# A change to a kernel

A Trainium2 kernel in raw Bass. Each change is traced through the code before it is run; then its result is given, and at the end why.

## The inputs

From the reference program:

~~~python
kernel_name = 'mk_adj_preln_d4_adj_r2_e38b14'
~~~

The reference program's inputs, by name, type and shape:

~~~text
x: float32 [64, 128, 384]
adj: float32 [64, 128, 128]
L0_gnn_Wq: float32 [384, 384]
L0_gnn_Wk: float32 [384, 384]
L0_gnn_Wv: float32 [384, 384]
L0_gnn_bv: float32 [384]
L0_gnn_Wo: float32 [384, 384]
L0_gnn_bo: float32 [384]
L1_gnn_W_left: float32 [384, 384]
L1_gnn_b_left: float32 [384]
L1_gnn_W_self: float32 [384, 384]
L1_gnn_b_self: float32 [384]
L1_gnn_W_right: float32 [384, 384]
L1_gnn_b_right: float32 [384]
L1_gnn_gamma: float32 [384]
L1_gnn_beta: float32 [384]
L2_gnn_Wl: float32 [2, 384, 384]
L2_gnn_bl: float32 [2, 384]
L2_gnn_Ws: float32 [2, 384, 384]
L2_gnn_bs: float32 [2, 384]
L2_gnn_Wr: float32 [2, 384, 384]
L2_gnn_br: float32 [2, 384]
L2_gnn_ln_w: float32 [2, 384]
L2_gnn_ln_b: float32 [2, 384]
L3_gnn_Wq: float32 [384, 384]
L3_gnn_Wk: float32 [384, 384]
L3_gnn_Wv: float32 [384, 384]
L3_gnn_bv: float32 [384]
L3_gnn_Wo: float32 [384, 384]
L3_gnn_bo: float32 [384]
~~~

## The kernel

This version passes the check below. Parts that the changes do not touch are left out, as marked.

~~~python
from contextlib import ExitStack
import concourse.bass as bass
from concourse import mybir
F32 = mybir.dt.float32
F32R = mybir.dt.float32r
ALU = mybir.AluOpType
ACT = mybir.ActivationFunctionType
AX = mybir.AxisListType
GRAPHS, NODES, FEATURES, HEADS = 64, 128, 384, 12
HEAD = FEATURES // HEADS
CHUNKS = FEATURES // 128
PER_CHUNK = HEADS // CHUNKS
GROUP = 4
GROUPS = GRAPHS // GROUP
SCORES = HEADS
BANKS_PER_GROUP = GROUP * CHUNKS
SCALE = float(FEATURES) ** -0.5
EPS_IN, EPS_OUT, EPS_SUM = 1e-5, 1e-12, 1e-10
BIAS_TIMES = {"attention0": 2.0, "attention3": 1.0}
PASSES = ("attention0", "convolution1", "convolution2a", "convolution2b", "attention3")
WEIGHTS, VECTORS = 4, 5
def build(nc, x_in, adj_in, consts_in, weights_in, vectors_in, out):
    x1 = nc.dram_tensor("x_after_0", [GRAPHS, NODES, FEATURES], F32, kind="Internal").ap()
    x2 = nc.dram_tensor("x_after_1", [GRAPHS, NODES, FEATURES], F32, kind="Internal").ap()
    h2 = nc.dram_tensor("h_inside_2", [GRAPHS, NODES, FEATURES], F32, kind="Internal").ap()
    x3 = nc.dram_tensor("x_after_2", [GRAPHS, NODES, FEATURES], F32, kind="Internal").ap()
    source = (x_in, x1, x2, h2, x3)
    residual = (x_in, x1, None, x2, x3)
    target = (x1, x2, h2, x3, out)
    with ExitStack() as ctx:
        def sb(name, shape, dtype=F32):
            return ctx.enter_context(nc.sbuf_tensor(name, shape, dtype))
        def sem(name):
            return ctx.enter_context(nc.semaphore(name))
# ... lines 35 to 42 left out
        vectors = sb("vectors", [128, 2, VECTORS, FEATURES])
# ... lines 44 to 46 left out
        ys = sb("ys", [128, GROUP, FEATURES])
# ... lines 48 to 71 left out
        left, right, own, normed = (scratch[:, k * FEATURES:(k + 1) * FEATURES] for k in range(4))
# ... lines 73 to 91 left out
        bank = [ctx.enter_context(nc.psum_tensor(f"bank{i}", [128, 512], F32)) for i in range(8)]
# ... lines 93 to 99 left out
        pass_done = sem("pass_done")
        weights_rounded, weights_split = sem("weights_rounded"), sem("weights_split")
        x_loaded, h_made = sem("x_loaded"), sem("h_made")
# ... lines 103 to 116 left out
        c_h_loaded = [sem(f"c_h_loaded{b}") for b in range(GROUP)]
        c_adj_loaded = [sem(f"c_adj_loaded{b}") for b in range(GROUP)]
        c_res_loaded = [sem(f"c_res_loaded{b}") for b in range(GROUP)]
        c_y_stored = [sem(f"c_y_stored{b}") for b in range(GROUP)]
        gT_made, gT_kept, gT_rounded = sem("gT_made"), sem("gT_kept"), sem("gT_rounded")
        gT_split, u_made = sem("gT_split"), sem("u_made")
        left_made, left_kept = sem("left_made"), sem("left_kept")
        right_made, right_kept = sem("right_made"), sem("right_kept")
        own_made, own_copied, own_kept = sem("own_made"), sem("own_copied"), sem("own_kept")
# ... lines 126 to 132 left out
        o_normed, o_scaled, o_shifted, c_y_kept = (
            sem("o_normed"), sem("o_scaled"), sem("o_shifted"), sem("c_y_kept"))
        matrices = [len(ms) for ms in weights_in]
        def loads_of_weight(p, w):
            return 16 * sum(1 for count in matrices[:p + 1] if w < count)
        def splits_of_weight(p, w):
            return sum(matrices[:p]) + w + 1
        def flat(ap):
            return ap.rearrange("p a b -> p (a b)")
        def vector(p, v):
            return vectors[:, p % 2, v, :]
        def finish_pass(eng, p):
            eng.drain().then_inc(pass_done, 1)
            eng.wait_ge(pass_done, 5 * (p + 1))
        def first_group(p):
            return GROUPS if PASSES[p] == "attention3" else 0 if p == 0 else GROUPS * (p - 1)
        def is_attention(p):
            return PASSES[p].startswith("attention")
        def normalises(p):
            return PASSES[p] != "convolution2b"
        def normalised(p, n):
            return n - first_group(p) + GROUPS * sum(1 for q in range(p) if normalises(q))
        def next_normalised(p, n, last):
            if not last:
                return normalised(p, n + 1) if normalises(p) else None
            more = p + 1 < len(PASSES) and normalises(p + 1)
            return normalised(p + 1, first_group(p + 1)) if more else None
        def groups_of(eng, p, body):
            n0 = first_group(p)
            body(n0, 0, True, False)
            with eng.Fori(1, GROUPS - 1) as i:
                body(i + n0, i, False, False)
            body(n0 + GROUPS - 1, GROUPS - 1, False, True)
        block = ctx.enter_context(nc.Block())
        @block.sync
        def _(sp):
            def graphs(dram, i):
                return dram[bass.ts(i, GROUP)].rearrange("b n d -> n b d")
            def graph(dram, i, b):
                return dram[bass.ds(i * GROUP + b, 1)].rearrange("b n d -> (b n) d")
            def load_weight(p, w):
                sp.dma_start(weights[:, w], weights_in[p][w].rearrange("(c k) n -> k c n", k=128)
                             ).then_inc(weight_loaded[w], 16)
            def load_vectors(p):
                for v, vec in enumerate(vectors_in[p]):
                    sp.dma_start(vector(p, v), vec.partition_broadcast(128)).then_inc(vectors_loaded[p], 16)
            def load_next_params(p):
                if p + 1 < len(PASSES):
                    sp.wait_ge(weights_split, sum(matrices[:p + 1]))
                    for w in range(matrices[p + 1]):
                        load_weight(p + 1, w)
                    load_vectors(p + 1)
            def wait_stored(p, groups):
                stored = a_y_stored if is_attention(p) else c_y_stored
                for s in stored:
                    sp.wait_ge(s, 16 * (first_group(p) + groups))
# ... lines 189 to 194 left out
            def load_adj(i):
                sp.dma_start(adj[:], graphs(adj_in, i)).then_inc(a_adj_loaded, 16)
            def load_adj_of_graph(i, b):
                sp.dma_start(adj[:, b], graph(adj_in, i, b)).then_inc(c_adj_loaded[b], 16)
            def attention(p):
# ... lines 200 to 203 left out
                def store(n, i, half):
                    sp.wait_ge(a_y_kept, GROUP * n + 2 * half + 2)
                    sp.dma_start(pairs[half, :, i], ys[:, 2 * half:2 * half + 2]).then_inc(a_y_stored[half], 16)
                def body(n, i, first, last):
                    if next_normalised(p, n, last) is not None:
                        sp.wait_ge(x_held, 2 * n + 2)
                        load_x(p, i, last)
                    if not first:
                        store(n - 1, i - 1, 1)
                    if not last or p + 1 < len(PASSES):
                        sp.wait_ge(scores_kept, BANKS_PER_GROUP * n + BANKS_PER_GROUP)
                    if not last:
                        load_adj(i + 1)
                    elif p + 1 < len(PASSES):
                        for b in range(GROUP):
                            load_adj_of_graph(0, b)
                    store(n, i, 0)
                    if last:
                        store(n, i, 1)
                groups_of(sp, p, body)
            def convolution(p):
                if residual[p] is not None:
                    for b in range(GROUP):
                        sp.dma_start(res[:, b], graph(residual[p], 0, b)).then_inc(c_res_loaded[b], 16)
                load_next_params(p)
                wait_stored(p - 1, GROUPS)
                def store(i, b, count, more):
                    sp.wait_ge(c_y_kept, count)
                    sp.dma_start(graph(target[p], i, b), ys[:, b]).then_inc(c_y_stored[b], 16)
                    if more and residual[p] is not None:
                        sp.dma_start(res[:, b], graph(residual[p], i + 1, b)).then_inc(c_res_loaded[b], 16)
                def body(n, i, first, last):
                    following = next_normalised(p, n, last)
                    if following is not None:
                        sp.wait_ge(h_made, GROUP * following)
                        load_x(p, i, last)
                    for b in range(GROUP):
                        sp.wait_ge(e_adj_done, GROUP * n + b + 1)
                        if not last:
                            load_adj_of_graph(i + 1, b)
                        elif not is_attention(p + 1):
                            load_adj_of_graph(0, b)
                        elif b == GROUP - 1:
                            load_adj(0)
                        if not last and not normalises(p):
                            sp.wait_ge(gT_made, GROUP * n + b + 1)
                            sp.dma_start(hs[:, b], graph(source[p], i + 1, b)).then_inc(c_h_loaded[b], 16)
                        if last and not normalises(p + 1):
                            sp.wait_ge(gT_made, GROUP * n + b + 1)
                            sp.wait_ge(c_y_stored[b], 16 * (first_group(p) + 1))
                            sp.dma_start(hs[:, b], graph(source[p + 1], 0, b)).then_inc(c_h_loaded[b], 16)
                        if b > 0:
                            store(i, b - 1, GROUP * n + b, not last)
                        elif not first:
                            store(i - 1, GROUP - 1, GROUP * n, True)
                    if last:
                        store(i, GROUP - 1, GROUP * n + GROUP, False)
                groups_of(sp, p, body)
            sp.dma_start(xs[:], graphs(x_in, 0)).then_inc(x_loaded, 16)
            sp.dma_start(consts[:], consts_in).then_inc(consts_loaded, 16)
            for w in range(matrices[0]):
                load_weight(0, w)
                if w == 1:
                    load_adj(0)
            load_vectors(0)
            for p in range(len(PASSES)):
                (attention if is_attention(p) else convolution)(p)
                finish_pass(sp, p)
            wait_stored(len(PASSES) - 1, GROUPS)
        @block.tensor
        def _(pe):
            def product(to, left_high, left_low, right_high, right_low, c):
                pe.matmul(to, left_high, right_high, start=c == 0, stop=False)
                pe.matmul(to, left_high, right_low, start=False, stop=False)
                return pe.matmul(to, left_low, right_high, start=False, stop=c == CHUNKS - 1)
            def attention(p):
                WQ, WK, WV, WO = range(4)
                def transpose_h(n, c, first):
                    if c == 0:
                        pe.wait_ge(h_made, GROUP * normalised(p, n) + GROUP)
                    if c < 2 and not first:
                        pe.wait_ge(v_kept, GROUP * n - GROUP + 3 + c)
# ... lines 286 to 445 left out
            def convolution(p):
                WL, WR, WS = range(3)
                def project(n, b, w, to, kept, made, first):
                    if first and b == 0:
                        pe.wait_ge(weights_split, splits_of_weight(p, w))
                    pe.wait_ge(gT_split, GROUP * n + b + 1)
                    pe.wait_ge(kept, GROUP * n + b)
                    for c in range(CHUNKS):
                        mm = product(to[:, 0:FEATURES], gT_high[:, b % 2, c], gT_low[:, b % 2, c],
                                     weights_high[:, w, c], weights_low[:, w, c], c)
                    mm.then_inc(made, 1)
                def transpose_attn(n, b):
                    pe.wait_ge(attn_done, GROUP * n + b + 1)
                    pe.wait_ge(attnT_kept, GROUP * n + b)
                    pe.transpose(attnT_bank[:, 0:128], attn[:], ident).then_inc(attnT_made, 1)
                def transpose_g(n, b):
                    if normalises(p):
                        pe.wait_ge(h_made, GROUP * normalised(p, n) + b + 1)
                    else:
                        pe.wait_ge(c_h_loaded[b], 16 * (n - first_group(p)) + 16)
                    pe.wait_ge(gT_rounded, GROUP * n + b)
                    for c in range(CHUNKS):
                        mm = pe.transpose(gT_bank[:, c * 128:(c + 1) * 128], hs[:, b, c * 128:(c + 1) * 128], ident)
                    mm.then_inc(gT_made, 1)
                def gram(n, b):
                    pe.wait_ge(gT_kept, GROUP * n + b + 1)
                    pe.wait_ge(u_exp_done, GROUP * n + b)
                    for c in range(CHUNKS):
                        mm = pe.matmul(u_bank[:, 0:128], gT[:, b % 2, c], gT[:, b % 2, c],
                                       start=c == 0, stop=c == CHUNKS - 1)
                    mm.then_inc(u_made, 1)
                def mix(n, b):
                    pe.wait_ge(mix_kept, GROUP * n + b)
                    pe.wait_ge(attnT_kept, GROUP * n + b + 1)
                    pe.wait_ge(left_kept, GROUP * n + b + 1)
                    pe.matmul(mix_bank[:, 0:FEATURES], attn_leftT[:], left[:], start=True, stop=False)
                    pe.wait_ge(right_kept, GROUP * n + b + 1)
                    pe.matmul(mix_bank[:, 0:FEATURES], attn_rightT[:], right[:], start=False, stop=True
                              ).then_inc(mix_made, 1)
                def body(n, i, first, last):
                    for b in range(GROUP):
                        more = not (last and b == GROUP - 1)
                        n1, b1 = (n, b + 1) if b + 1 < GROUP else (n + 1, 0)
                        project(n, b, WL, left_bank, left_kept, left_made, first)
                        transpose_attn(n, b)
                        if more:
                            transpose_g(n1, b1)
                        project(n, b, WR, right_bank, right_kept, right_made, first)
                        if more:
                            gram(n1, b1)
                        project(n, b, WS, own_bank, own_copied, own_made, first)
                        mix(n, b)
                n0 = first_group(p)
                transpose_g(n0, 0)
                gram(n0, 0)
                groups_of(pe, p, body)
            pe.wait_ge(consts_loaded, 16)
            for p in range(len(PASSES)):
                (attention if is_attention(p) else convolution)(p)
                finish_pass(pe, p)
        @block.scalar
        def _(act):
            def normalise(number, b):
                if b == 0:
                    act.wait_ge(rstd_done, number + 1)
                act.activation(hs[:, b], xs[:, b], ACT.Relu, bias=shift[:, b:b + 1],
                               scale=rstd[:, b:b + 1]).then_inc(h_made, 1)
            def round_weight(p, w):
                act.wait_ge(weight_loaded[w], loads_of_weight(p, w))
                act.copy(flat(weights_high[:, w]), flat(weights[:, w])).then_inc(weights_rounded, 1)
            def attention(p):
                def round_hT(n, c):
                    act.wait_ge(hT_made, CHUNKS * n + c + 1)
                    act.copy(flat(hT_high[:, c]), proj_bank[c % 2][:, :]).then_inc(hT_rounded, 1)
                def keep_q(n, m):
                    act.wait_ge(q_made, CHUNKS * n + m + 1)
                    act.mul(flat(qT[:, m]), proj_bank[(m + 1) % 2][:, :], SCALE).then_inc(q_kept, 1)
# ... lines 523 to 528 left out
                def exponentials(n, b):
                    act.wait_ge(max_taken, GROUP * n + b + 1)
                    act.activation(probs[:, b], probs[:, b], ACT.Exp).then_inc(exp_done, 1)
                def keep_probsT(n, b, m):
                    t = CHUNKS * b + m
                    act.wait_ge(probsT_made, BANKS_PER_GROUP * n + t + 1)
                    act.copy(flat(probsT[:, m]), probsT_bank[t % 2][:, :]).then_inc(probsT_kept, 1)
                def round_headsT(n, b):
                    act.wait_ge(headsT_made, GROUP * n + b + 1)
                    act.copy(flat(headsT_high[:, b % 2]), headsT_bank[:, 0:FEATURES]).then_inc(headsT_rounded, 1)
# ... lines 539 to 543 left out
                def keep_all_probsT(n, b):
                    for m in range(CHUNKS):
                        keep_probsT(n, b, m)
                def body(n, i, first, last):
                    following = next_normalised(p, n, last)
                    if not first:
                        keep_all_probsT(n - 1, 2)
                    hold_x(n)
                    if not first:
                        round_headsT(n - 1, 2)
                    if not first:
                        keep_probsT(n - 1, 3, 0)
                        keep_probsT(n - 1, 3, 1)
                    exponentials(n, 0)
                    if not first:
                        keep_probsT(n - 1, 3, 2)
                    if not first:
                        round_headsT(n - 1, 3)
                    exponentials(n, 1)
                    keep_all_probsT(n, 0)
                    if following is not None:
                        normalise(following, 0)
                    round_headsT(n, 0)
                    keep_probsT(n, 1, 0)
                    keep_probsT(n, 1, 1)
                    if following is not None:
                        for b in (1, 2, 3):
                            normalise(following, b)
                    keep_probsT(n, 1, 2)
                    if not last:
                        for c in range(CHUNKS):
                            round_hT(n + 1, c)
                        round_headsT(n, 1)
                        keep_q(n + 1, 0)
                        exponentials(n, 2)
                        keep_q(n + 1, 1)
                        keep_q(n + 1, 2)
                        exponentials(n, 3)
                        keep_k(n + 1, 0)
                        keep_k(n + 1, 1)
                        keep_k(n + 1, 2)
                    else:
                        exponentials(n, 2)
                        round_headsT(n, 1)
                        exponentials(n, 3)
                        keep_all_probsT(n, 2)
                        round_headsT(n, 2)
                        keep_all_probsT(n, 3)
                        round_headsT(n, 3)
# ... lines 593 to 606 left out
            def convolution(p):
                def keep_gT(n, b):
                    act.wait_ge(gT_made, GROUP * n + b + 1)
                    act.copy(flat(gT[:, b % 2]), gT_bank[:, 0:FEATURES]).then_inc(gT_kept, 1)
                    act.copy(flat(gT_high[:, b % 2]), gT_bank[:, 0:FEATURES]).then_inc(gT_rounded, 1)
                def copy_own(n, b):
                    act.wait_ge(own_made, GROUP * n + b + 1)
                    act.wait_ge(mix_kept, GROUP * n + b)
                    act.copy(own[:], own_bank[:, 0:FEATURES]).then_inc(own_copied, 1)
                def exponentials(n, b):
                    act.wait_ge(u_max_found, GROUP * n + b + 1)
                    act.mul(neg_max_scaled[:], neg_max[:], SCALE).then_inc(u_max_scaled, 1)
                    act.wait_ge(u_max_scaled, GROUP * n + b + 1)
                    act.activation(e[:], u_bank[:, 0:128], ACT.Exp, bias=neg_max_scaled[:], scale=SCALE,
                                   accum_out=e_sum[:]).then_inc(u_exp_done, 1)
                def normalise_out(count, b):
                    act.wait_ge(o_rstd_done, count)
                    act.activation(normed[:], mixed[:, b % 2], ACT.Identity, bias=o_shift[:, b % 2:b % 2 + 1],
                                   scale=o_rstd[:, b % 2:b % 2 + 1]).then_inc(o_normed, 1)
                def body(n, i, first, last):
                    following = next_normalised(p, n, last)
                    for b in range(GROUP):
                        more = not (last and b == GROUP - 1)
                        n1, b1 = (n, b + 1) if b + 1 < GROUP else (n + 1, 0)
                        if more:
                            keep_gT(n1, b1)
                        if b > 0 or not first:
                            normalise_out(GROUP * n + b, (b - 1) % GROUP)
                        if more:
                            exponentials(n1, b1)
                        copy_own(n, b)
                        if b == 2 and following is not None:
                            for b2 in range(GROUP):
                                normalise(following, b2)
                    if last:
                        normalise_out(GROUP * n + GROUP, GROUP - 1)
                n0 = first_group(p)
                round_weight(p, 0)
                keep_gT(n0, 0)
                round_weight(p, 1)
                exponentials(n0, 0)
                round_weight(p, 2)
                groups_of(act, p, body)
            for b in range(GROUP):
                normalise(0, b)
            for p in range(len(PASSES)):
                (attention if is_attention(p) else convolution)(p)
                finish_pass(act, p)
        @block.gpsimd
        def _(pool):
            def reciprocal_deviation(n):
                pool.wait_ge(var_done, n + 1)
                pool.tensor_tensor(rstd[:], var_eps[:], minus_half[:], ALU.pow).then_inc(pow_done, 1)
                pool.wait_ge(pow_done, n + 1)
                pool.tensor_tensor(shift[:], neg_mean[:], rstd[:], ALU.mult).then_inc(rstd_done, 1)
            def attention(p):
                BV, BO = range(2)
                pool.wait_ge(vectors_loaded[p], 16 * len(vectors_in[p]))
                def keep_residual(n, b, first):
                    if not first:
                        pool.wait_ge(a_y_kept, GROUP * (n - 1) + b + 1)
                    if b < 2:
                        pool.wait_ge(x_loaded, 16 * normalised(p, n) + 16)
                        x_of = xs[:, b]
                    else:
# ... lines 672 to 684 left out
                def body(n, i, first, last):
                    for b in (0, 1):
                        keep_residual(n, b, first)
                    if not first:
                        normalise_probs(n - 1, 3)
                    take_max(n, 0)
                    take_max(n, 1)
                    normalise_probs(n, 0)
                    normalise_probs(n, 1)
                    following = next_normalised(p, n, last)
                    if following is not None:
                        reciprocal_deviation(following)
                    for b in (2, 3):
                        keep_residual(n, b, first)
                    take_max(n, 2)
                    take_max(n, 3)
                    normalise_probs(n, 2)
                    if last:
                        normalise_probs(n, 3)
                groups_of(pool, p, body)
            def convolution(p):
                BL, BR, BS, GAMMA, BETA = range(5)
                def add_own_bias(n, b):
                    pool.wait_ge(own_copied, GROUP * n + b + 1)
                    pool.tensor_tensor(own[:], own[:], vector(p, BS), ALU.add).then_inc(own_kept, 1)
                def split_gT(n, b):
                    pool.wait_ge(gT_rounded, GROUP * n + b + 1)
                    pool.tensor_tensor(flat(gT_low[:, b % 2]), flat(gT[:, b % 2]), flat(gT_high[:, b % 2]).bitcast(F32),
                                       ALU.subtract).then_inc(gT_split, 1)
                def out_deviation(count, b):
                    pool.wait_ge(o_var, count)
                    pool.tensor_tensor(o_rstd[:, b % 2:b % 2 + 1], o_var_eps[:], minus_half[:, 0:1], ALU.pow
                                       ).then_inc(o_pow, 1)
                    pool.wait_ge(o_pow, count)
                    pool.tensor_tensor(o_shift[:, b % 2:b % 2 + 1], o_neg_mean[:], o_rstd[:, b % 2:b % 2 + 1],
                                       ALU.mult).then_inc(o_rstd_done, 1)
                def scale_and_shift(count):
                    pool.wait_ge(o_normed, count)
                    pool.tensor_tensor(normed[:], normed[:], vector(p, GAMMA), ALU.mult).then_inc(o_scaled, 1)
                    pool.wait_ge(o_scaled, count)
                    pool.tensor_tensor(normed[:], normed[:], vector(p, BETA), ALU.add).then_inc(o_shifted, 1)
                def body(n, i, first, last):
                    following = next_normalised(p, n, last)
                    for b in range(GROUP):
                        n1, b1 = (n, b + 1) if b + 1 < GROUP else (n + 1, 0)
                        if b > 0 or not first:
                            out_deviation(GROUP * n + b, (b - 1) % GROUP)
                        if not (last and b == GROUP - 1):
                            split_gT(n1, b1)
                        if b > 0 or not first:
                            scale_and_shift(GROUP * n + b)
                        add_own_bias(n, b)
                        if b == 1 and following is not None:
                            reciprocal_deviation(following)
                    if last:
                        out_deviation(GROUP * n + GROUP, GROUP - 1)
                        scale_and_shift(GROUP * n + GROUP)
                split_gT(first_group(p), 0)
                pool.wait_ge(vectors_loaded[p], 16 * len(vectors_in[p]))
                groups_of(pool, p, body)
            pool.memset(minus_half[:], -0.5)
            pool.memset(kT[:], 0.0).then_inc(keys_zeroed, 1)
            pool.wait_ge(keys_zeroed, 1)
            reciprocal_deviation(0)
# ... lines 749 to 753 left out
        def _(dve):
            def wait_in_memset(sem_, value):
                dve.wait_ge(sem_, value)
                dve.memset(spare[:], 0.0)
            def split_weight(p, w):
                dve.wait_ge(weight_loaded[w], loads_of_weight(p, w))
                dve.wait_ge(weights_rounded, splits_of_weight(p, w))
                dve.tensor_tensor(flat(weights_low[:, w]), flat(weights[:, w]), flat(weights_high[:, w]).bitcast(F32),
                                  ALU.subtract).then_inc(weights_split, 1)
            def wait_stored_before(p, b):
                if is_attention(p) and p > 0:
                    dve.wait_ge(c_y_stored[b], 16 * (first_group(p - 1) + GROUPS))
                elif not is_attention(p) and is_attention(p - 1):
                    dve.wait_ge(a_y_stored[b // 2], 16 * (first_group(p - 1) + GROUPS))
            def moments_of(n):
                dve.wait_ge(x_loaded, 16 * n + 16)
                for b in range(GROUP):
                    ins = dve.bn_stats(stats[:, b], xs[:, b])
                ins.then_inc(bn_done, 1)
                wait_in_memset(bn_done, n + 1)
                for b in range(GROUP):
                    ins = dve.bn_aggr(moments[:, b], stats[:, b])
                ins.then_inc(mv_done, 1)
                dve.wait_ge(mv_done, n + 1)
                dve.tensor_scalar(neg_mean[:], moments[:, :, 0], -1.0, None, ALU.mult)
                dve.tensor_scalar(var_eps[:], moments[:, :, 1], EPS_IN, None, ALU.add).then_inc(var_done, 1)
            def attention(p):
                BV, BO = range(2)
                n0 = first_group(p)
                def split_hT(n, c):
                    dve.wait_ge(hT_rounded, CHUNKS * n + c + 1)
                    dve.tensor_tensor(flat(hT_low[:, c]), proj_bank[c % 2][:, :], flat(hT_high[:, c]).bitcast(F32),
                                      ALU.subtract).then_inc(hT_kept, 1)
# ... lines 787 to 793 left out
                def split_headsT(n, b):
                    dve.wait_ge(headsT_rounded, GROUP * n + b + 1)
                    dve.tensor_tensor(flat(headsT_low[:, b % 2]), headsT_bank[:, 0:FEATURES],
                                      flat(headsT_high[:, b % 2]).bitcast(F32), ALU.subtract).then_inc(headsT_kept, 1)
# ... lines 798 to 813 left out
                def find_max(n, b):
                    dve.wait_ge(scores_kept, BANKS_PER_GROUP * n + CHUNKS * b + CHUNKS)
                    dve.tensor_reduce(row_max[:, b], probs[:, b], AX.X, ALU.max).then_inc(max_found, 1)
                def find_abs(n, b):
                    dve.tensor_reduce(row_abs[:, b], probs[:, b], AX.X, ALU.max, apply_absolute_value=True
                                      ).then_inc(abs_found, 1)
# ... lines 820 to 827 left out
                def keep_y(n, b):
                    dve.wait_ge(a_y_stored[b // 2], 16 * n)
                    dve.wait_ge(res_made, GROUP * n + b + 1)
                    dve.wait_ge(y_made, GROUP * n + b + 1)
                    dve.tensor_tensor(ys[:, b], y_bank[:, 0:FEATURES], res[:, b], ALU.add).then_inc(a_y_kept, 1)
                def body(n, i, first, last):
                    for m in range(CHUNKS):
                        add_bias(n, 0, m)
                    if not first:
                        invert_sums(n - 1, 3)
                    keep_v(n, 0)
                    find_max(n, 0)
                    find_abs(n, 0)
                    keep_v(n, 1)
                    if not first:
                        split_headsT(n - 1, 2)
                    for m in range(CHUNKS):
                        add_bias(n, 1, m)
                    find_max(n, 1)
                    find_abs(n, 1)
                    invert_sums(n, 0)
                    if not first:
                        keep_y(n - 1, 2)
                        split_headsT(n - 1, 3)
                    add_bias(n, 2, 0)
                    keep_v(n, 2)
                    add_bias(n, 2, 1)
                    keep_v(n, 3)
                    invert_sums(n, 1)
                    add_bias(n, 2, 2)
                    if not first:
                        keep_y(n - 1, 3)
                    following = next_normalised(p, n, last)
                    if following is not None:
                        moments_of(following)
                    add_bias(n, 3, 0)
                    split_headsT(n, 0)
                    add_bias(n, 3, 1)
                    find_max(n, 2)
                    add_bias(n, 3, 2)
                    find_abs(n, 2)
                    if not last:
                        split_hT(n + 1, 0)
                        split_hT(n + 1, 1)
                    keep_y(n, 0)
                    if not last:
                        split_hT(n + 1, 2)
                        split_headsT(n, 1)
                    find_max(n, 3)
                    if not last:
                        find_abs(n, 3)
                        keep_y(n, 1)
                        invert_sums(n, 2)
                        for m in range(CHUNKS):
                            keep_k(n + 1, m)
                    else:
                        find_abs(n, 3)
                        invert_sums(n, 2)
                        split_headsT(n, 1)
                        invert_sums(n, 3)
                        keep_y(n, 1)
                        split_headsT(n, 2)
                        keep_y(n, 2)
                        split_headsT(n, 3)
                        keep_y(n, 3)
# ... lines 893 to 895 left out
                for w in (1, 2, 3):
                    split_weight(p, w)
                dve.wait_ge(vectors_loaded[p], 16 * len(vectors_in[p]))
                if p == 0:
                    dve.wait_ge(keys_zeroed, 1)
# ... lines 901 to 903 left out
                for m in range(CHUNKS):
                    keep_k(n0, m)
                groups_of(dve, p, body)
            def convolution(p):
                BL, BR, BS, GAMMA, BETA = range(5)
                n0 = first_group(p)
                residuals = 0 if p == 1 else -GROUPS
                def keep_side(n, b, to, bank_, v, made, kept):
                    dve.wait_ge(made, GROUP * n + b + 1)
                    dve.tensor_tensor(to[:], bank_[:, 0:FEATURES], vector(p, v), ALU.add).then_inc(kept, 1)
                def split_attn(n, b):
                    dve.wait_ge(attnT_made, GROUP * n + b + 1)
                    dve.tensor_tensor(attn_leftT[:], attnT_bank[:, 0:128], later, ALU.mult)
                    dve.tensor_tensor(attn_rightT[:], attnT_bank[:, 0:128], earlier, ALU.mult).then_inc(attnT_kept, 1)
                def find_max(n, b):
                    dve.wait_ge(u_made, GROUP * n + b + 1)
                    dve.tensor_reduce(neg_max[:], u_bank[:, 0:128], AX.X, ALU.max, negate=True).then_inc(u_max_found, 1)
                def attention_rows(n, b):
                    dve.wait_ge(c_adj_loaded[b], 16 * n + 16)
                    dve.wait_ge(u_exp_done, GROUP * n + b + 1)
                    dve.tensor_tensor_reduce(out=e_adj[:], in0=e[:], in1=adj[:, b], scale=1.0, scalar=0.0,
                                             op0=ALU.mult, op1=ALU.add, accum_out=e_adj_sum[:]).then_inc(e_adj_done, 1)
                    dve.wait_ge(e_adj_done, GROUP * n + b + 1)
                    dve.scalar_tensor_tensor(out=denom[:], in0=e_sum[:], scalar=EPS_SUM, in1=e_adj_sum[:],
                                             op0=ALU.mult, op1=ALU.add).then_inc(denom_done, 1)
                    dve.wait_ge(denom_done, GROUP * n + b + 1)
                    dve.reciprocal(inv_denom[:], denom[:]).then_inc(denom_inverted, 1)
                    dve.wait_ge(denom_inverted, GROUP * n + b + 1)
                    dve.tensor_scalar(attn[:], e_adj[:], inv_denom[:], None, ALU.mult).then_inc(attn_done, 1)
                    dve.wait_ge(attn_done, GROUP * n + b + 1)
                    dve.tensor_tensor_reduce(out=attn_ident[:], in0=attn[:], in1=ident, scale=1.0, scalar=0.0,
                                             op0=ALU.mult, op1=ALU.add, accum_out=diag[:, b % 2:b % 2 + 1]
                                             ).then_inc(diag_done, 1)
                def mix_own(n, b):
                    dve.wait_ge(own_kept, GROUP * n + b + 1)
                    dve.wait_ge(diag_done, GROUP * n + b + 1)
                    dve.wait_ge(mix_made, GROUP * n + b + 1)
                    dve.scalar_tensor_tensor(out=mixed[:, b % 2], in0=own[:], scalar=diag[:, b % 2:b % 2 + 1],
                                             in1=mix_bank[:, 0:FEATURES], op0=ALU.mult, op1=ALU.add
                                             ).then_inc(mix_kept, 1)
                    dve.wait_ge(mix_kept, GROUP * n + b + 1)
                    dve.bn_stats(o_stats[:], mixed[:, b % 2]).then_inc(o_bn, 1)
                    wait_in_memset(o_bn, GROUP * n + b + 1)
                    dve.bn_aggr(o_moments[:], o_stats[:]).then_inc(o_mv, 1)
                    dve.wait_ge(o_mv, GROUP * n + b + 1)
                    dve.tensor_scalar(o_neg_mean[:], o_moments[:, 0:1], -1.0, None, ALU.mult)
                    dve.tensor_scalar(o_var_eps[:], o_moments[:, 1:2], EPS_OUT, None, ALU.add).then_inc(o_var, 1)
                def keep_y(n, b, count):
                    dve.wait_ge(c_y_stored[b], 16 * n)
                    if residual[p] is not None:
                        dve.wait_ge(c_res_loaded[b], 16 * (n + residuals) + 16)
                    dve.wait_ge(o_shifted, count)
                    if residual[p] is not None:
                        dve.scalar_tensor_tensor(out=ys[:, b], in0=normed[:], scalar=0.0, in1=res[:, b],
                                                 op0=ALU.max, op1=ALU.add).then_inc(c_y_kept, 1)
                    else:
                        dve.tensor_scalar(ys[:, b], normed[:], 0.0, None, ALU.max).then_inc(c_y_kept, 1)
                def body(n, i, first, last):
                    following = next_normalised(p, n, last)
                    for b in range(GROUP):
                        more = not (last and b == GROUP - 1)
                        n1, b1 = (n, b + 1) if b + 1 < GROUP else (n + 1, 0)
                        keep_side(n, b, left, left_bank, BL, left_made, left_kept)
                        split_attn(n, b)
                        keep_side(n, b, right, right_bank, BR, right_made, right_kept)
                        if b == 1 and following is not None:
                            moments_of(following)
                        if more:
                            find_max(n1, b1)
                            attention_rows(n1, b1)
                        if b > 0:
                            keep_y(n, b - 1, GROUP * n + b)
                        elif not first:
                            keep_y(n - 1, GROUP - 1, GROUP * n)
                        mix_own(n, b)
                    if last:
                        keep_y(n, GROUP - 1, GROUP * n + GROUP)
                split_weight(p, 0)
                find_max(n0, 0)
                split_weight(p, 1)
                split_weight(p, 2)
                attention_rows(n0, 0)
                dve.wait_ge(vectors_loaded[p], 16 * len(vectors_in[p]))
                for b in range(GROUP):
                    wait_stored_before(p, b)
                groups_of(dve, p, body)
            dve.wait_ge(consts_loaded, 16)
            moments_of(0)
# ... lines 992 to 994 left out
def kernel(x, adj, L0_gnn_Wq, L0_gnn_Wk, L0_gnn_Wv, L0_gnn_bv, L0_gnn_Wo, L0_gnn_bo, L1_gnn_W_left, L1_gnn_b_left,
# ... lines 996 to 1003 left out
    def give(name, a):
        arrays[name] = np.ascontiguousarray(a)
        return nc.dram_tensor(name, arrays[name].shape, mybir.dt.from_np(arrays[name].dtype),
                              kind="ExternalInput").ap()
# ... lines 1008 to 1016 left out
    vectors = (
        (L0_gnn_bv, L0_gnn_bo),
        (L1_gnn_b_left, L1_gnn_b_right, L1_gnn_b_self, L1_gnn_gamma, L1_gnn_beta),
        (L2_gnn_bl[0], L2_gnn_br[0], L2_gnn_bs[0], L2_gnn_ln_w[0], L2_gnn_ln_b[0]),
        (L2_gnn_bl[1], L2_gnn_br[1], L2_gnn_bs[1], L2_gnn_ln_w[1], L2_gnn_ln_b[1]),
        (L3_gnn_bv, L3_gnn_bo),
# ... lines 1023 to 1026 left out
    out = nc.dram_tensor("y_out", (GRAPHS, NODES, FEATURES), F32, kind="ExternalOutput").ap()
# ... lines 1028 to 1030 left out
~~~

## The check

Each version is built for the chip and then run in the instruction-level simulator with its race detector on. The run must end, and the outputs must be finite and agree with the reference within bounds. A version can fail by a data race, a semaphore race, a deadlock, NaN or inf, wrong values, a read of memory that it has not written, or a refusal by the build. The simulator fills memory that was never written with NaN and refuses most reads of bytes that still belong to an earlier tile. The race detector takes semaphore waits and drains, with what follows from them, as order. Queue order serves between TensorE's matmuls and transposes, except in the row-tile case below; on another engine it does not order a compute instruction's write after an earlier compute instruction's read, whatever the distance. It also counts as data races, when nothing orders them, two engines on one PSUM bank and 32-partition quadrant, reads included; two matmuls from different row tiles of one tiling mode into one bank and quadrant; and two Pool instructions in which different Q7 cores both read or both write the same 16 partitions, the cores being counted from each operand's start partition. A wait on an engine's compute instruction covers its earlier compute instructions. Most reads of SBUF or PSUM bytes last written under another tensor's name are refused, padding included.

## Change 1, to the kernel above

~~~diff
--- before.py
+++ after.py
@@ -141,9 +141,19 @@
             return ap.rearrange("p a b -> p (a b)")
         def vector(p, v):
             return vectors[:, p % 2, v, :]
+        def goes_on(p):
+            return 0 <= p < len(PASSES) - 1 and PASSES[p].startswith("convolution") and PASSES[p + 1].startswith("convolution")
         def finish_pass(eng, p):
-            eng.drain().then_inc(pass_done, 1)
-            eng.wait_ge(pass_done, 5 * (p + 1))
+            if not goes_on(p):
+                eng.drain().then_inc(pass_done, 1)
+                eng.wait_ge(pass_done, 5 * sum(1 for q in range(p + 1) if not goes_on(q)))
+        def after(p, n, b, last):
+            n1, b1 = (n, b + 1) if b + 1 < GROUP else (n + 1, 0)
+            ends = last and b == GROUP - 1
+            return not ends or goes_on(p), n1, b1, p + 1 if ends and goes_on(p) else p
+        def before(p, b, first):
+            starts = first and b == 0
+            return not starts or goes_on(p - 1), (b - 1) % GROUP, p - 1 if starts else p
         def first_group(p):
             return GROUPS if PASSES[p] == "attention3" else 0 if p == 0 else GROUPS * (p - 1)
         def is_attention(p):
@@ -225,11 +235,14 @@
                 if residual[p] is not None:
                     for b in range(GROUP):
                         sp.dma_start(res[:, b], graph(residual[p], 0, b)).then_inc(c_res_loaded[b], 16)
-                load_next_params(p)
-                wait_stored(p - 1, GROUPS)
-                def store(i, b, count, more):
+                if goes_on(p - 1):
+                    wait_stored(p - 1, GROUPS - 1)
+                else:
+                    load_next_params(p)
+                    wait_stored(p - 1, GROUPS)
+                def store(of, i, b, count, more):
                     sp.wait_ge(c_y_kept, count)
-                    sp.dma_start(graph(target[p], i, b), ys[:, b]).then_inc(c_y_stored[b], 16)
+                    sp.dma_start(graph(target[of], i, b), ys[:, b]).then_inc(c_y_stored[b], 16)
                     if more and residual[p] is not None:
                         sp.dma_start(res[:, b], graph(residual[p], i + 1, b)).then_inc(c_res_loaded[b], 16)
                 def body(n, i, first, last):
@@ -253,11 +266,15 @@
                             sp.wait_ge(c_y_stored[b], 16 * (first_group(p) + 1))
                             sp.dma_start(hs[:, b], graph(source[p + 1], 0, b)).then_inc(c_h_loaded[b], 16)
                         if b > 0:
-                            store(i, b - 1, GROUP * n + b, not last)
+                            store(p, i, b - 1, GROUP * n + b, not last)
                         elif not first:
-                            store(i - 1, GROUP - 1, GROUP * n, True)
-                    if last:
-                        store(i, GROUP - 1, GROUP * n + GROUP, False)
+                            store(p, i - 1, GROUP - 1, GROUP * n, True)
+                        elif goes_on(p - 1):
+                            store(p - 1, GROUPS - 1, GROUP - 1, GROUP * n, False)
+                            load_next_params(p)
+                            wait_stored(p - 1, GROUPS)
+                    if last and not goes_on(p):
+                        store(p, i, GROUP - 1, GROUP * n + GROUP, False)
                 groups_of(sp, p, body)
             sp.dma_start(xs[:], graphs(x_in, 0)).then_inc(x_loaded, 16)
             sp.dma_start(consts[:], consts_in).then_inc(consts_loaded, 16)
@@ -458,11 +475,11 @@
                     pe.wait_ge(attn_done, GROUP * n + b + 1)
                     pe.wait_ge(attnT_kept, GROUP * n + b)
                     pe.transpose(attnT_bank[:, 0:128], attn[:], ident).then_inc(attnT_made, 1)
-                def transpose_g(n, b):
-                    if normalises(p):
-                        pe.wait_ge(h_made, GROUP * normalised(p, n) + b + 1)
+                def transpose_g(of, n, b):
+                    if normalises(of):
+                        pe.wait_ge(h_made, GROUP * normalised(of, n) + b + 1)
                     else:
-                        pe.wait_ge(c_h_loaded[b], 16 * (n - first_group(p)) + 16)
+                        pe.wait_ge(c_h_loaded[b], 16 * (n - first_group(of)) + 16)
                     pe.wait_ge(gT_rounded, GROUP * n + b)
                     for c in range(CHUNKS):
                         mm = pe.transpose(gT_bank[:, c * 128:(c + 1) * 128], hs[:, b, c * 128:(c + 1) * 128], ident)
@@ -484,20 +501,20 @@
                               ).then_inc(mix_made, 1)
                 def body(n, i, first, last):
                     for b in range(GROUP):
-                        more = not (last and b == GROUP - 1)
-                        n1, b1 = (n, b + 1) if b + 1 < GROUP else (n + 1, 0)
+                        more, n1, b1, of = after(p, n, b, last)
                         project(n, b, WL, left_bank, left_kept, left_made, first)
                         transpose_attn(n, b)
                         if more:
-                            transpose_g(n1, b1)
+                            transpose_g(of, n1, b1)
                         project(n, b, WR, right_bank, right_kept, right_made, first)
                         if more:
                             gram(n1, b1)
                         project(n, b, WS, own_bank, own_copied, own_made, first)
                         mix(n, b)
                 n0 = first_group(p)
-                transpose_g(n0, 0)
-                gram(n0, 0)
+                if not goes_on(p - 1):
+                    transpose_g(p, n0, 0)
+                    gram(n0, 0)
                 groups_of(pe, p, body)
             pe.wait_ge(consts_loaded, 16)
             for p in range(len(PASSES)):
@@ -626,26 +643,36 @@
                 def body(n, i, first, last):
                     following = next_normalised(p, n, last)
                     for b in range(GROUP):
-                        more = not (last and b == GROUP - 1)
-                        n1, b1 = (n, b + 1) if b + 1 < GROUP else (n + 1, 0)
+                        more, n1, b1, of = after(p, n, b, last)
+                        another, b_before, _ = before(p, b, first)
                         if more:
                             keep_gT(n1, b1)
-                        if b > 0 or not first:
-                            normalise_out(GROUP * n + b, (b - 1) % GROUP)
+                        if of > p:
+                            act.wait_ge(left_made, GROUP * n1)
+                            round_weight(of, 0)
+                        if another:
+                            normalise_out(GROUP * n + b, b_before)
                         if more:
                             exponentials(n1, b1)
+                        if of > p:
+                            act.wait_ge(right_made, GROUP * n1)
+                            round_weight(of, 1)
                         copy_own(n, b)
+                        if of > p:
+                            act.wait_ge(own_made, GROUP * n1)
+                            round_weight(of, 2)
                         if b == 2 and following is not None:
                             for b2 in range(GROUP):
                                 normalise(following, b2)
-                    if last:
+                    if last and not goes_on(p):
                         normalise_out(GROUP * n + GROUP, GROUP - 1)
                 n0 = first_group(p)
-                round_weight(p, 0)
-                keep_gT(n0, 0)
-                round_weight(p, 1)
-                exponentials(n0, 0)
-                round_weight(p, 2)
+                if not goes_on(p - 1):
+                    round_weight(p, 0)
+                    keep_gT(n0, 0)
+                    round_weight(p, 1)
+                    exponentials(n0, 0)
+                    round_weight(p, 2)
                 groups_of(act, p, body)
             for b in range(GROUP):
                 normalise(0, b)
@@ -718,28 +745,30 @@
                     pool.wait_ge(o_pow, count)
                     pool.tensor_tensor(o_shift[:, b % 2:b % 2 + 1], o_neg_mean[:], o_rstd[:, b % 2:b % 2 + 1],
                                        ALU.mult).then_inc(o_rstd_done, 1)
-                def scale_and_shift(count):
+                def scale_and_shift(of, count):
                     pool.wait_ge(o_normed, count)
-                    pool.tensor_tensor(normed[:], normed[:], vector(p, GAMMA), ALU.mult).then_inc(o_scaled, 1)
+                    pool.tensor_tensor(normed[:], normed[:], vector(of, GAMMA), ALU.mult).then_inc(o_scaled, 1)
                     pool.wait_ge(o_scaled, count)
-                    pool.tensor_tensor(normed[:], normed[:], vector(p, BETA), ALU.add).then_inc(o_shifted, 1)
+                    pool.tensor_tensor(normed[:], normed[:], vector(of, BETA), ALU.add).then_inc(o_shifted, 1)
                 def body(n, i, first, last):
                     following = next_normalised(p, n, last)
                     for b in range(GROUP):
-                        n1, b1 = (n, b + 1) if b + 1 < GROUP else (n + 1, 0)
-                        if b > 0 or not first:
-                            out_deviation(GROUP * n + b, (b - 1) % GROUP)
-                        if not (last and b == GROUP - 1):
+                        more, n1, b1, _ = after(p, n, b, last)
+                        another, b_before, of = before(p, b, first)
+                        if another:
+                            out_deviation(GROUP * n + b, b_before)
+                        if more:
                             split_gT(n1, b1)
-                        if b > 0 or not first:
-                            scale_and_shift(GROUP * n + b)
+                        if another:
+                            scale_and_shift(of, GROUP * n + b)
                         add_own_bias(n, b)
                         if b == 1 and following is not None:
                             reciprocal_deviation(following)
-                    if last:
+                    if last and not goes_on(p):
                         out_deviation(GROUP * n + GROUP, GROUP - 1)
-                        scale_and_shift(GROUP * n + GROUP)
-                split_gT(first_group(p), 0)
+                        scale_and_shift(p, GROUP * n + GROUP)
+                if not goes_on(p - 1):
+                    split_gT(first_group(p), 0)
                 pool.wait_ge(vectors_loaded[p], 16 * len(vectors_in[p]))
                 groups_of(pool, p, body)
             pool.memset(minus_half[:], -0.5)
@@ -907,7 +936,9 @@
             def convolution(p):
                 BL, BR, BS, GAMMA, BETA = range(5)
                 n0 = first_group(p)
-                residuals = 0 if p == 1 else -GROUPS
+                def residual_of(of, n):
+                    with_one = sum(1 for q in range(of) if not is_attention(q) and residual[q] is not None)
+                    return 16 * (n - first_group(of) + GROUPS * with_one) + 16
                 def keep_side(n, b, to, bank_, v, made, kept):
                     dve.wait_ge(made, GROUP * n + b + 1)
                     dve.tensor_tensor(to[:], bank_[:, 0:FEATURES], vector(p, v), ALU.add).then_inc(kept, 1)
@@ -948,12 +979,12 @@
                     dve.wait_ge(o_mv, GROUP * n + b + 1)
                     dve.tensor_scalar(o_neg_mean[:], o_moments[:, 0:1], -1.0, None, ALU.mult)
                     dve.tensor_scalar(o_var_eps[:], o_moments[:, 1:2], EPS_OUT, None, ALU.add).then_inc(o_var, 1)
-                def keep_y(n, b, count):
+                def keep_y(of, n, b, count):
                     dve.wait_ge(c_y_stored[b], 16 * n)
-                    if residual[p] is not None:
-                        dve.wait_ge(c_res_loaded[b], 16 * (n + residuals) + 16)
+                    if residual[of] is not None:
+                        dve.wait_ge(c_res_loaded[b], residual_of(of, n))
                     dve.wait_ge(o_shifted, count)
-                    if residual[p] is not None:
+                    if residual[of] is not None:
                         dve.scalar_tensor_tensor(out=ys[:, b], in0=normed[:], scalar=0.0, in1=res[:, b],
                                                  op0=ALU.max, op1=ALU.add).then_inc(c_y_kept, 1)
                     else:
@@ -961,8 +992,8 @@
                 def body(n, i, first, last):
                     following = next_normalised(p, n, last)
                     for b in range(GROUP):
-                        more = not (last and b == GROUP - 1)
-                        n1, b1 = (n, b + 1) if b + 1 < GROUP else (n + 1, 0)
+                        more, n1, b1, of = after(p, n, b, last)
+                        another, b_before, of_before = before(p, b, first)
                         keep_side(n, b, left, left_bank, BL, left_made, left_kept)
                         split_attn(n, b)
                         keep_side(n, b, right, right_bank, BR, right_made, right_kept)
@@ -970,19 +1001,25 @@
                             moments_of(following)
                         if more:
                             find_max(n1, b1)
+                        if of > p:
+                            split_weight(of, 0)
+                        if more:
                             attention_rows(n1, b1)
-                        if b > 0:
-                            keep_y(n, b - 1, GROUP * n + b)
-                        elif not first:
-                            keep_y(n - 1, GROUP - 1, GROUP * n)
+                        if of > p:
+                            split_weight(of, 1)
+                        if another:
+                            keep_y(of_before, n if b > 0 else n - 1, b_before, GROUP * n + b)
                         mix_own(n, b)
-                    if last:
-                        keep_y(n, GROUP - 1, GROUP * n + GROUP)
-                split_weight(p, 0)
-                find_max(n0, 0)
-                split_weight(p, 1)
-                split_weight(p, 2)
-                attention_rows(n0, 0)
+                        if of > p:
+                            split_weight(of, 2)
+                    if last and not goes_on(p):
+                        keep_y(p, n, GROUP - 1, GROUP * n + GROUP)
+                if not goes_on(p - 1):
+                    split_weight(p, 0)
+                    find_max(n0, 0)
+                    split_weight(p, 1)
+                    split_weight(p, 2)
+                    attention_rows(n0, 0)
                 dve.wait_ge(vectors_loaded[p], 16 * len(vectors_in[p]))
                 for b in range(GROUP):
                     wait_stored_before(p, b)
~~~

### Trace

**Step 1. Hunks in order.**
- Helpers: `goes_on`, `after` and `before` are new; `finish_pass` drops its drain and `pass_done` where `goes_on(p)`.
- Sync: later `load_next_params` and full `wait_stored`; `store` takes `of`; the last store of a pass moves into the next pass (`ys`, `c_y_stored`, `target`).
- Tensor: `transpose_g(of, ...)` and `gram` for the next pass run in the last body (`gT_bank`, `u_bank`).
- Scalar: `round_weight(of, 0..2)` moves into the last body behind `left_made`, `right_made`, `own_made`; `normalise_out` crosses passes.
- Pool: `scale_and_shift(of, ...)`; `split_gT` and `out_deviation` cross passes.
- Vector: `residual_of`, `keep_y(of, ...)`, `split_weight(of, ...)` in the last body; prologue only where no pass flows in.

**Step 2. Constants.** Passes 1, 2, 3 are convolutions, so `goes_on` is true for p=1 and p=2 only; `goes_on(-1)` is false through `0 <= p`. Barriers remain after passes 0, 3 and 4, with thresholds 5, 10 and 15 against five engines. `first_group` gives 0, 0, 16, 32, 16, so convolution counts run on: (15,3) is graph 64, then (16,0) is graph 65. `after(1,15,3,True)` gives (True, 16, 0, 2), and `before(2,0,True)` gives (True, 3, 1). In a `Fori` trip `first` and `last` are False, so `of == p` and the added lines are not emitted. `n - first_group(of)` on a loop value has the form already used in the `c_h_loaded` wait. The numbering agrees.

**Step 3. Can weights be overwritten while pass 1 still reads them?** At b=3 of n=15, Scalar waits `left_made` 64, `right_made` 64, `own_made` 64 before rounding matrices 0, 1, 2. Each is incremented on the last matmul of `project(15,3,...)`, the last use of that matrix. `split_weight` writes `weights_low` after `weights_rounded` 8, 9, 10, hence after those waits. Raw `weights` of pass 2 come from `load_next_params(1)`, and `weight_loaded` is waited. Tensor reads in pass 2 wait `weights_split` 8, 9, 10 in `project` with `first and b == 0`. Both directions are held by semaphores.

**Step 4. Does the last body of pass 1 deadlock?** Tensor, b=3: WL(15,3), `transpose_attn` (`attn_done` 64, from the b=2 trip), `transpose_g(2,16,0)` with `h_made` 4*32+1=129. Scalar normalised group 32 at its b=2, before this trip. Scalar's `keep_gT(16,0)` then meets `gT_made` 65, `left_made` 64 is met, and weight 0 is rounded. `normalise_out(63,2)` needs `o_var` 63 from `mix_own(15,2)`, already behind. `gram(16,0)` follows WR(15,3), and Vector's `find_max(16,0)` follows both `keep_side` calls. Vector's `split_weight(2,0)` needs only the rounding issued before Scalar's `exponentials(16,0)`. `attention_rows(16,0)` needs `u_exp_done` 65 and `c_adj_loaded[0]` 272; Sync issued that load at its b=0 of this body after `e_adj_done` 61. Scalar rounds 1, copies own after `own_made` 64, rounds 2. Vector splits 1, runs `keep_y(1,15,2,63)` and `mix_own(15,3)`, then splits 2. No wait points back.

**Step 5. First body of pass 2, count 64.** Sync passes `wait_stored(1,15)`: threshold 240 on each semaphore, and group 14 b=3 was stored at b=0 of the last body. It passes `h_made` 132 and `e_adj_done` 65, then stores with `c_y_kept` 64. That comes from Vector's `keep_y(1,15,3,64)`, which needs `attention_rows(16,1)` first; its `c_adj_loaded[1]` 272 was loaded in the old pass. Pool's `out_deviation(64,3)` takes `o_var` 64, Scalar's `normalise_out(64,3)` follows, and Pool's `scale_and_shift(1,64)` raises `o_shifted` to 64. Slot 3 % 2 = 1 is where `mix_own(15,3)` put `mixed`. The chain ends.

**Step 6. Vectors share slots by p % 2; does loading pass 3 wipe gamma and beta of pass 1?** `load_next_params(2)` follows `store(p - 1, ...)`, hence `c_y_kept` 64, hence `o_shifted` 64, after Pool's final use of slot 1. `add_own_bias(15,3)` precedes on Pool, and the `keep_side` calls precede on Vector. The same holds at count 128 for pass 4's vectors over pass 2's slot 0. `weights_split` thresholds 10 and 13 are reached in the earlier pass's last body. The moved load therefore neither overwrites early nor blocks.

**Step 7. DRAM reads before the final store.** Pass 2's first `load_x` wants group 1 of `x2`; 15 groups are waited. Later groups, 15 included, are read after `wait_stored(1,16)`. `load_x` is left out, so its own waits are not judged. Pass 3 reads `hs` for group 1 of `h2` after `wait_stored(2,15)`, and group 0 was read in pass 2's last body behind `c_y_stored[b]` 16*17=272. Pass 3's residual of `x2` group 0 is loaded before its new wait, but Sync already waited all of `x2` inside pass 2. `res` itself was last read by the `keep_y` that raised `c_y_kept` to 64, which Sync also waited.

**Step 8. Residual counts and `ys`.** `residual_of(1,15)` is 256, which 1+15 loads reach. `residual_of(3,32)` is 16*(32-32+16)+16=272, the first load of pass 3. For `ys`, `keep_y(2,16,0)` waits `c_y_stored[0]` 256, group 15's store. A store is issued only after the `keep_y` that waited the previous count, so the 240 and 256 thresholds cannot be met by mixed increments.

**Step 9. What did the removed drains guard?** `normed`: `normalise_out(64)` follows `o_var` 64, issued after `keep_y(15,2)`. `o_neg_mean`: `mix_own(16,0)` follows `o_shifted` 64. `left` and `right`: `mix_own(15,3)` waited `mix_made` 64. `own`: `copy_own(16,0)` waits `mix_kept` 64. `attn`: `split_attn(15,3)` waited `attnT_made` 64. `e`: `exponentials(16,0)` waits `u_max_found` 65, behind the older readers on Vector. `gT`: `transpose_g` waits `gT_rounded` 64 for the bank; slot 0 of `gT_high` was last read by the (15,2) projections, and Scalar's `keep_gT(16,0)` waits `gT_made` 65, raised after them. In PSUM, the Trainium skill's PSUM page forbids two engines on one bank and quadrant; `gram(16,0)` waits `u_exp_done` 64, and `project(16,0)` waits `left_kept`, `right_kept`, `own_copied` 64. Bank assignments are left out, but these accesses keep the order of a trip within a pass.

**Step 10. Pass 2 into pass 3.** `transpose_g(3,32,0)` waits `c_h_loaded[0]` 16. Sync issues that load at b=0 after `gT_made` 125, so the old `hs[:,0]` is finished with; no normalisation writes `hs` there because `next_normalised(2,31,True)` is None. Pass 3 weights were loaded in pass 2's first body, well before `round_weight(3,0)`. Pass 3 ends with its own store, `keep_y`, `normalise_out` and `scale_and_shift` under `not goes_on(p)`, and then the barrier.

**Step 11. Weighing.** No fault appears in the printed lines. The riskiest new access is loading pass 3's vectors over pass 1's gamma and beta, closed by `sp.wait_ge(c_y_kept, count)` with count 64. Next is rounding weights in the last body, closed by the three `*_made` waits. The remaining doubt lies in `load_x` and the bank aliases, which are left out. The forecast is a pass.

Verdict before the run: it passes the check (chance of passing: 88 in 100).

### Result

The version passed the check.

## Why change 1 passed

A near version failed with a data race:

~~~text
RaceCondition: Single-core race (core 0)
WRITE(vectors) without proper synchronization with prior op READ(vectors) which is Pool instruction #651, but this WRITE is only synchronized with Pool instructions through #647. The current op is SDMA packets on HWDGE queue of SP (qSPDynamicHW) engines 0,1,2,3,4,5,6,7,8,9,10,11,12,13,14,15 (#305 on engine 0).
Prior Instruction I-6371 :  PL TensorTensor wait:S[o_normed]>=64 out=[dt.float32@probs_set+1152:[[6144, 128], [1, 384]]] in=[dt.float32@probs_set+1152:[[6144, 128], [1, 384]], dt.float32@vectors_set+3072:[[3840, 128], [1, 384]]] op=AluOpType.mult  update:S[o_scaled]++1
[cut]
~~~

From that version to this one:

~~~diff
--- before.py
+++ after.py
@@ -236,6 +236,9 @@
                     for b in range(GROUP):
                         sp.dma_start(res[:, b], graph(residual[p], 0, b)).then_inc(c_res_loaded[b], 16)
-                load_next_params(p)
-                wait_stored(p - 1, GROUPS - 1 if goes_on(p - 1) else GROUPS)
+                if goes_on(p - 1):
+                    wait_stored(p - 1, GROUPS - 1)
+                else:
+                    load_next_params(p)
+                    wait_stored(p - 1, GROUPS)
                 def store(of, i, b, count, more):
                     sp.wait_ge(c_y_kept, count)
@@ -269,4 +272,5 @@
                         elif goes_on(p - 1):
                             store(p - 1, GROUPS - 1, GROUP - 1, GROUP * n, False)
+                            load_next_params(p)
                             wait_stored(p - 1, GROUPS)
                     if last and not goes_on(p):
~~~

The most exposed access is the load of pass 3's vectors. `vectors[:, p % 2, v, :]` puts passes 1 and 3 in the same slot, and change 1 moves Pool's `scale_and_shift(1, 64)` into pass 2's first body, with no drain between the passes. In this version `load_next_params(p)` follows `store(p - 1, GROUPS - 1, GROUP - 1, GROUP * n, False)`, whose `sp.wait_ge(c_y_kept, count)` waits for 64. Vector raises that only after `dve.wait_ge(o_shifted, count)`, so Pool's gamma and beta reads are finished.

The near version called `load_next_params(p)` at the head of `convolution(p)`, before that store, with only `weights_split` 10 in front. Its message names this pair: the Pool read waits `S[o_normed]>=64` and reads `vectors_set+3072`, which is 1*5*384 + 3*384, GAMMA in slot 1. The writer is an SP DMA into `vectors`. Order reached only Pool #647, likely `add_own_bias(15,3)`: Vector's last weight split follows `mix_own(15,3)`, which waits `own_kept` 64. Two `out_deviation` operations and `split_gT` then lead to #651. The deciding rule is in the check's text and the message: a write issued by one engine needs a semaphore path from another engine's earlier read of the same bytes. In the kernel before change 1, Sync's last store of pass 1 already waited `c_y_kept` 64 before the load, and the pass-end drain and `pass_done` wait gave the order a second time.

The trace in hindsight. The forecast was right. Step 6 decided it: it asked whether pass 3's vectors wipe pass 1's gamma and beta, and followed `c_y_kept` 64 back to `o_shifted` 64, the path whose absence the near run reports. Recounted: `pass_done` 5, 10, 15; `weights_split` 10 and 13; `h_made` 129 and 132; `c_adj_loaded` 272; residual waits 256 and 272; `gT_made` 125. Step 7 rested on the left-out `load_x`, and step 9's PSUM part on left-out bank assignments; the pass settles both for the simulator only. No run on a chip is shown.

To carry over. When a barrier between passes is removed and buffers alternate by pass parity, find the last deferred read of the slot two passes back, and check that the refill waits on something raised after that read, not merely on another engine's weight-split count.
